# A change to a kernel

A Trainium2 kernel in raw Bass. Each change is traced through the code before it is run; then its result is given, and at the end why.

## The inputs

From the reference program:

~~~python
kernel_name = 'mk_adj_resnorm_d4_adj_r2_bdc6b2'
~~~

The reference program's inputs, by name, type and shape:

~~~text
x: float32 [128, 128, 256]
adj: float32 [128, 128]
L0_gnn_b: float32 [128]
L1_gnn_weight: float32 [256, 256]
L1_gnn_bias: float32 [256]
L2_gnn_w_qkv: float32 [256, 768]
L2_gnn_w_proj: float32 [256, 256]
L2_gnn_b_proj: float32 [256]
L2_gnn_ln_gamma: float32 [256]
L2_gnn_ln_beta: float32 [256]
L3_gnn_Wq: float32 [256, 256]
L3_gnn_bq: float32 [256]
L3_gnn_Wk: float32 [256, 256]
L3_gnn_bk: float32 [256]
L3_gnn_Wv: float32 [256, 256]
L3_gnn_bv: float32 [256]
L3_gnn_Wo: float32 [256, 256]
L3_gnn_bo: float32 [256]
~~~

## The kernel

This version passes the check below.

~~~python
from contextlib import ExitStack
import concourse.bass as bass
from concourse import mybir
F32 = mybir.dt.float32
F32R = mybir.dt.float32r
ALU = mybir.AluOpType
ACT = mybir.ActivationFunctionType
AX_X = mybir.AxisListType.X
P = 128
PAIR = 2
HEADS = 8
NEG_BIG = -1e30
FAR = 3e38
LN_EPS = 1e-5
LAG = {"L0": 0, "L1": 1, "a": 2, "a_tail": 3, "a_out": 4, "c": 5, "c_tail": 6}
LAST_LAG = 7
USES = [
    ("yT", "L1", 0), ("pv_c", "c_tail", 1), ("xT_c", "c", 0),
    ("q_c", "c", 0), ("k_c", "c", 1), ("proj_c", "c_tail", 0), ("v_c", "c", 1),
    ("h1", "L1", 0),
    ("A0", "L0", 1), ("pv_a", "a_tail", 0), ("xT_a", "a", 1),
    ("q_a", "a", 1), ("k_a", "a", 0), ("proj_a", "a_tail", 1), ("v_a", "a", 0),
]
NAMES = [u for u, _, _ in USES]
def gnn_stack_kernel(nc, x, adj, b0, w1, b1, wqkv2, wp2, bp2, gam2, bet2,
                     wq3, bq3, wk3, bk3, wv3, bv3, wo3, bo3, out):
    B, N, D = x.shape
    HD = D // HEADS
    DC = D // P
    GROUPS = B // PAIR
    SCALE = float(HD) ** -0.5
    PERIOD = 2
    HEAD_TURNS = 4
    assert N == P and HD == 32 and DC == 2 and GROUPS % PERIOD == 0
    x_v = x.rearrange("(g b) m d -> g m b d", b=PAIR)
    out_v = out.rearrange("(g b) m d -> g m b d", b=PAIR)
    with ExitStack() as ctx:
        def sb(name, shape):
            return ctx.enter_context(nc.sbuf_tensor(name, shape, F32))
        def halves(name, shape):
            return tuple(ctx.enter_context(nc.sbuf_tensor(f"{name}_{half}", shape, F32R))
                         for half in ("upper", "lower"))
        def ps(name, shape):
            return ctx.enter_context(nc.psum_tensor(name, shape, F32))
        def sem(name):
            return ctx.enter_context(nc.semaphore(name))
        ident = sb("ident", [P, P])
        adj_sb = sb("adj_sb", [P, N])
        adjT = sb("adjT", [P, N])
        w1_sb = halves("w1", [P, DC, D])
        wqkv_sb = {L: halves(f"wqkv_{L}", [P, DC, 3 * D]) for L in "ac"}
        wo_sb = {L: halves(f"wo_{L}", [P, DC, D]) for L in "ac"}
        b0_col = sb("b0_col", [P, 1])
        bq_col = sb("bq_col", [P, DC])
        bk_col = sb("bk_col", [P, DC])
        bv_col = sb("bv_col", [P, DC])
        bv_wide = sb("bv_wide", [P, DC, P])
        b1_row = sb("b1_row", [P, D])
        bp2_row = sb("bp2_row", [P, D])
        gam_row = sb("gam_row", [P, D])
        bet_row = sb("bet_row", [P, D])
        bo_row = sb("bo_row", [P, D])
        neg_half = sb("neg_half", [P, PAIR])
        ones = sb("ones", [P, P])
        bias = {"a": sb("bias_a", [P, N]), "c": sb("bias_c", [P, N])}
        x0 = sb("x0", [P, 2, PAIR, D])
        t0 = sb("t0", [P, PAIR, D])
        mx0 = sb("mx0", [P, PAIR])
        r0 = sb("r0", [P, PAIR])
        x1 = sb("x1", [P, 2, PAIR, D])
        x1b = sb("x1b", [P, PAIR, D])
        yT = halves("yT", [P, PAIR, DC, N])
        h1 = sb("h1_sb", [P, PAIR, D])
        x2 = sb("x2", [P, 2, PAIR, D])
        x2b = sb("x2b", [P, 2, PAIR, D])
        o_sb = sb("o_sb", [P, PAIR, D])
        ox = sb("ox", [P, PAIR, D])
        w_ln = sb("w_ln", [P, PAIR, D])
        h2 = sb("h2", [P, PAIR, D])
        x3 = sb("x3", [P, 2, PAIR, D])
        x3b = sb("x3b", [P, 2, PAIR, D])
        h3 = sb("h3", [P, PAIR, D])
        out_sb = sb("out_sb", [P, 2, PAIR, D])
        xin = {"a": x2, "c": x3}
        xT, qT, kT, v, nt, E, nmax, esum, rinv = ({} for _ in range(9))
        for L in "ac":
            xT[L] = halves(f"xT_{L}", [P, DC, PAIR * N])
            qT[L] = sb(f"qT_{L}_sb", [P, DC, PAIR * N])
            kT[L] = sb(f"kT_{L}_sb", [P, DC, PAIR * N])
            v[L] = sb(f"v_{L}_sb", [P, PAIR, D])
            nt[L] = sb(f"nt_{L}_sb", [P, PAIR, HEADS, N])
            E[L] = sb(f"E_{L}_sb", [P, PAIR, HEADS, N])
            nmax[L] = sb(f"nmax_{L}", [P, PAIR, HEADS])
            esum[L] = sb(f"esum_{L}", [P, PAIR, HEADS])
            rinv[L] = sb(f"rinv_{L}", [P, PAIR, HEADS])
        pT = [[sb(f"pT_sb{u}{b}", [P, 4, N]) for b in range(PAIR)] for u in range(2)]
        oT = halves("oT", [P, PAIR, DC, N])
        SPLIT = {"xT_a": xT["a"], "xT_c": xT["c"], "yT": yT, "pv_a": oT, "pv_c": oT}
        gate = sb("gate", [P, 1])
        gate_m = sb("gate_m", [P, 4])
        NORMS = ("n0", "n1", "ni", "no", "nc")
        st = {n: sb(f"st_{n}", [P, PAIR, 6]) for n in NORMS}
        mv = {n: sb(f"mv_{n}", [P, PAIR, 2]) for n in NORMS}
        ve = {n: sb(f"ve_{n}", [P, PAIR]) for n in NORMS}
        rstd = {n: sb(f"rstd_{n}", [P, PAIR]) for n in NORMS}
        S = ps("S", [P, 4, 512])
        PT = [ps(f"PT{c}", [P, 4, N]) for c in range(2)]
        GB = [ps(f"GB{k}", [P, 512]) for k in range(2)]
        s_adj = sem("adj_loaded")
        s_b0 = sem("b0_loaded")
        s_small = sem("small_constants_loaded")
        s_ident = sem("ident_made")
        s_ones = sem("ones_made")
        s_half = sem("neg_half_made")
        s_setup = sem("setup_vector")
        s_adjT = sem("adjT_done")
        s_adjTc = sem("adjT_copied")
        s_bvwo = sem("bvwo_done")
        s_ready = sem("constants_ready")
        x_loaded = [sem(f"x_loaded{p}") for p in range(2)]
        stored = [sem(f"stored{p}") for p in range(2)]
        done = {u: sem(f"{u}_done") for u in NAMES}
        drained = {u: sem(f"{u}_drained") for u in NAMES}
        upper_made = {u: sem(f"{u}_upper") for u in SPLIT}
        s_wcopied = sem("weight_upper")
        s_wsplit = sem("weight_split")
        s_whole = [sem(f"weight_loaded{n}") for n in range(7)]
        r0_made = sem("r0_made")
        mx0_made = sem("mx0_made")
        t0_made = sem("t0_made")
        x1_made = sem("x1_made")
        x1b_made = sem("x1b_made")
        x2_made = sem("x2_made")
        x2b_made = sem("x2b_made")
        ox_made = sem("ox_made")
        w_made = sem("w_made")
        h2_made = sem("h2_made")
        x3_made = sem("x3_made")
        x3b_made = sem("x3b_made")
        out_made = sem("out_made")
        xin_made = {"a": x2_made, "c": x3_made}
        s_done = {L: sem(f"scores_{L}_done") for L in "ac"}
        masked, exped, inverted, normed, pT_done, pT_copied = ({} for _ in range(6))
        for L in "ac":
            masked[L] = sem(f"masked_{L}")
            exped[L] = sem(f"exped_{L}")
            inverted[L] = sem(f"inverted_{L}")
            normed[L] = sem(f"normed_{L}")
            pT_done[L] = [sem(f"pT_{L}_done{c}") for c in range(2)]
            pT_copied[L] = [sem(f"pT_{L}_copied{c}") for c in range(2)]
        stats_made = {n: sem(f"stats_{n}") for n in NORMS}
        aggr_made = {n: sem(f"aggr_{n}") for n in NORMS}
        var_made = {n: sem(f"var_{n}") for n in NORMS}
        rstd_made = {n: sem(f"rstd_{n}") for n in NORMS}
        def runs(stage, rep):
            return 0 <= rep - LAG[stage] < GROUPS
        def engine_program(eng, body):
            for i in range(PERIOD * HEAD_TURNS):
                body(i, i)
            with eng.Fori(HEAD_TURNS, GROUPS // PERIOD) as turn:
                for p in range(PERIOD):
                    body(turn * PERIOD + p, PERIOD * HEAD_TURNS + p)
            for i in range(GROUPS, GROUPS + LAST_LAG):
                body(i, i)
        def unit_head(u, n):
            return n // 2 * 4 + 2 * u + n % 2
        def bank(use):
            return GB[USES[NAMES.index(use)][2]]
        def wait_bank(pe, use, i, rep):
            n = rep * len(USES) + NAMES.index(use)
            for m in range(n - 1, -1, -1):
                before, stage, k = USES[m % len(USES)]
                then = m // len(USES)
                if k == USES[NAMES.index(use)][2] and runs(stage, then):
                    pe.wait_ge(drained[before], i - (rep - then) - LAG[stage] + 1)
                    return
        block = ctx.enter_context(nc.Block())
        def columns(pair, n):
            return tuple(w[:, :, n * D:(n + 1) * D] for w in pair)
        def staged(tile, at, n):
            flat = tile[:, :, :, :].rearrange("p b h n -> p (b h n)")
            return flat[:, at:at + DC * n].rearrange("p (c n) -> p c n", c=DC)
        W = DC * D
        wo3_sb = staged(E["c"], W, D)
        BY_UNIT = (wo3, wp2)
        SPLIT_WEIGHTS = [
            (w1, staged(nt["c"], 0, D), w1_sb),
            (wqkv2, staged(nt["a"], 0, 3 * D), wqkv_sb["a"]),
            (wp2, staged(nt["c"], W, D), wo_sb["a"]),
            (wq3, staged(nt["c"], 2 * W, D), columns(wqkv_sb["c"], 0)),
            (wk3, staged(nt["c"], 3 * W, D), columns(wqkv_sb["c"], 1)),
            (wv3, staged(E["c"], 0, D), columns(wqkv_sb["c"], 2)),
            (wo3, wo3_sb, wo_sb["c"]),
        ]
        EVERY_WEIGHT = len(SPLIT_WEIGHTS)
        ROWS = [(b1, b1_row), (bp2, bp2_row), (gam2, gam_row), (bet2, bet_row), (bo3, bo_row)]
        N_SMALL_DMAS = 2 * DC + 2 * DC + len(ROWS)
        def whole_loaded(n):
            return 16 * DC if SPLIT_WEIGHTS[n][0] in BY_UNIT else 16
        @block.sync
        def _(sp):
            sp.dma_start(adj_sb[:, :], adj).then_inc(s_adj, 16)
            sp.dma_start(b0_col[:, :], b0.rearrange("(p o) -> p o", o=1)).then_inc(s_b0, 16)
            def load_weight(n):
                src, whole, _ = SPLIT_WEIGHTS[n]
                if src in BY_UNIT:
                    for c in range(DC):
                        sp.dma_start(whole[c * P // 2:(c + 1) * P // 2, :, :],
                                     src[c * P:(c + 1) * P, :].rearrange("(u p) n -> p u n", p=P // 2)
                                     ).then_inc(s_whole[n], 16)
                else:
                    sp.dma_start(whole, src.rearrange("(c p) n -> p c n", p=P)).then_inc(s_whole[n], 16)
            def load_small():
                for src, dst in ROWS:
                    sp.dma_start(dst[:, :],
                                 src.rearrange("(o n) -> o n", o=1).to_broadcast([P, D])).then_inc(s_small, 16)
                for c in range(DC):
                    for u in range(2):
                        sp.dma_start(bv_col[c * P // 2:(c + 1) * P // 2, u:u + 1],
                                     bv3[(2 * c + u) * P // 2:(2 * c + u + 1) * P // 2]
                                     .rearrange("(p o) -> p o", o=1)).then_inc(s_small, 16)
                for dst, src in ((bq_col, bq3), (bk_col, bk3)):
                    for c in range(DC):
                        sp.dma_start(dst[:, c:c + 1],
                                     src[c * P:(c + 1) * P].rearrange("(p o) -> p o", o=1)).then_inc(s_small, 16)
            def body(i, rep):
                p = rep % 2
                if runs("L0", rep):
                    g = i
                    if rep >= 2:
                        sp.wait_ge(t0_made, 2 * (g - 1))
                    sp.dma_start(x0[:, p, :, :], x_v[g]).then_inc(x_loaded[p], 16)
                if rep == 0:
                    load_weight(0)
                if rep == 1:
                    load_weight(1)
                    load_small()
                    for n in range(2, EVERY_WEIGHT):
                        load_weight(n)
                if 0 <= rep - LAST_LAG < GROUPS:
                    g = i - LAST_LAG
                    sp.wait_ge(out_made, 2 * (g + 1))
                    q = (rep - LAST_LAG) % 2
                    sp.dma_start(out_v[g], out_sb[:, q, :, :]).then_inc(stored[q], 16)
            engine_program(sp, body)
            for p in range(2):
                sp.wait_ge(stored[p], 16 * GROUPS // 2)
        @block.tensor
        def _(pe):
            pe.wait_ge(s_ident, 2)
            pe.wait_ge(s_adj, 16)
            pe.transpose(PT[1][:, 0, :], adj_sb[:, :], ident[:, :]).then_inc(s_adjT, 1)
            pe.wait_ge(s_adjTc, 1)
            def bias_through_projection():
                pe.wait_ge(s_setup, DC)
                pe.wait_ge(s_whole[EVERY_WEIGHT - 1], whole_loaded(EVERY_WEIGHT - 1))
                for c in range(DC):
                    last = pe.matmul(PT[0][:, 0:2, :], bv_wide[:, c, :], wo3_sb[:, c, :],
                                     start=(c == 0), stop=(c == DC - 1))
                last.then_inc(s_bvwo, 1)
            def transpose_input(L, i, rep):
                if not runs(L, rep):
                    return
                g, p = i - LAG[L], (rep - LAG[L]) % 2
                o = bank(f"xT_{L}")
                wait_bank(pe, f"xT_{L}", i, rep)
                pe.wait_ge(xin_made[L], 2 * (g + 1))
                for c in range(DC):
                    for b in range(PAIR):
                        n = c * PAIR + b
                        last = pe.transpose(o[:, n * N:(n + 1) * N], xin[L][:, p, b, c * P:(c + 1) * P],
                                            ident[:, :])
                last.then_inc(done[f"xT_{L}"], 1)
            def queries(L, i, rep):
                project_T("q", 0, L, i, rep)
            def keys(L, i, rep):
                project_T("k", 1, L, i, rep)
            def project_T(what, n, L, i, rep):
                if not runs(L, rep):
                    return
                w = columns(wqkv_sb[L], n)
                o = bank(f"{what}_{L}")
                wait_bank(pe, f"{what}_{L}", i, rep)
                g = i - LAG[L]
                pe.wait_ge(upper_made[f"xT_{L}"], g + 1)
                for m in range(DC):
                    for part, (s, x) in enumerate(((0, 0), (1, 0), (0, 1))):
                        if m == 0 and part == 2:
                            pe.wait_ge(drained[f"xT_{L}"], g + 1)
                        for c in range(DC):
                            last = pe.matmul(o[:, m * PAIR * N:(m + 1) * PAIR * N],
                                             w[s][:, c, m * P:(m + 1) * P], xT[L][x][:, c, :],
                                             start=(part == 0 and c == 0), stop=(part == 2 and c == DC - 1))
                last.then_inc(done[f"{what}_{L}"], 1)
            def rows_product(o, data, w, lower, value):
                for b in range(PAIR):
                    for part, (x, s) in enumerate(((0, 0), (0, 1), (1, 0))):
                        if b == 0 and part == 2:
                            pe.wait_ge(lower, value)
                        for c in range(DC):
                            last = pe.matmul(o[:, b * D:(b + 1) * D], data(x, b, c), w[s][:, c, :],
                                             start=(part == 0 and c == 0), stop=(part == 2 and c == DC - 1))
                return last
            def project_v(L, i, rep):
                if not runs(L, rep):
                    return
                wait_bank(pe, f"v_{L}", i, rep)
                rows_product(bank(f"v_{L}"), lambda x, b, c: xT[L][x][:, c, b * N:(b + 1) * N],
                             columns(wqkv_sb[L], 2), drained[f"xT_{L}"],
                             i - LAG[L] + 1).then_inc(done[f"v_{L}"], 1)
            def scores(L, u, b, stage, i, rep):
                if not runs(stage, rep):
                    return
                g = i - LAG[stage]
                if (u, b) == (0, 0):
                    pe.wait_ge(drained[f"q_{L}"], g + 1)
                    pe.wait_ge(drained[f"k_{L}"], g + 1)
                if b == 0:
                    M, other, back = ("a", "a_tail", 0) if L == "c" else ("c", "c", u)
                    if runs(other, rep - back):
                        pe.wait_ge(masked[M], 2 * (i - back - LAG[other]) + u + 1)
                    elif rep - LAG[stage] >= 1:
                        pe.wait_ge(masked[L], 2 * (g - 1) + u + 1)
                for c in range(DC):
                    for r in (2 * u, 2 * u + 1):
                        rows = slice(32 * r, 32 * r + 32)
                        n = (b * DC + c) * N
                        last = pe.matmul(S[:, r, n:n + N], qT[L][rows, c, b * N:(b + 1) * N],
                                         kT[L][rows, c, b * N:(b + 1) * N], start=True, stop=True)
                if b == 1:
                    last.then_inc(s_done[L], 1)
            def turn(L, u, b, i, rep):
                stage = f"{L}_tail"
                if not runs(stage, rep):
                    return
                g = i - LAG[stage]
                pe.wait_ge(normed[L], 2 * g + u + 1)
                M, back = ("c", 0) if L == "a" else ("a", 1)
                if u == 1:
                    pe.wait_ge(pT_copied[L][b], 2 * g + 1)
                elif runs(f"{M}_tail", rep - back):
                    pe.wait_ge(pT_copied[M][b], 2 * (i - back - LAG[f"{M}_tail"] + 1))
                elif rep - LAG[stage] >= 1:
                    pe.wait_ge(pT_copied[L][b], 2 * g)
                for n in range(4):
                    last = pe.transpose(PT[b][:, n, :], E[L][:, u, 4 * b + n, :], ident[:, :])
                last.then_inc(pT_done[L][b], 1)
            def values(L, u, b, i, rep):
                stage = f"{L}_tail"
                if not runs(stage, rep):
                    return
                g = i - LAG[stage]
                if (u, b) == (0, 0):
                    wait_bank(pe, f"pv_{L}", i, rep)
                    pe.wait_ge(drained[f"v_{L}"], g + 1)
                pe.wait_ge(pT_copied[L][b], 2 * g + u + 1)
                o = bank(f"pv_{L}")
                at = (b * DC + u) * N
                for n in range(4):
                    h = unit_head(u, n)
                    last = pe.matmul(o[32 * n:32 * n + 32, at:at + N], v[L][:, b, h * HD:(h + 1) * HD],
                                     pT[u][b][:, n, :], start=True, stop=True)
                if (u, b) == (1, PAIR - 1):
                    last.then_inc(done[f"pv_{L}"], 1)
            def project_out(L, i, rep):
                stage = f"{L}_tail"
                if not runs(stage, rep):
                    return
                g = i - LAG[stage]
                wait_bank(pe, f"proj_{L}", i, rep)
                pe.wait_ge(upper_made[f"pv_{L}"], g + 1)
                rows_product(bank(f"proj_{L}"), lambda x, b, c: oT[x][:, b, c, :], wo_sb[L],
                             drained[f"pv_{L}"], g + 1).then_inc(done[f"proj_{L}"], 1)
            def l1_neighbours(i, rep):
                if not runs("L1", rep):
                    return
                g, p = i - LAG["L1"], (rep - LAG["L1"]) % 2
                o = bank("yT")
                wait_bank(pe, "yT", i, rep)
                pe.wait_ge(x1_made, 2 * (g + 1))
                for b in range(PAIR):
                    for c in range(DC):
                        n = b * DC + c
                        last = pe.matmul(o[:, n * N:(n + 1) * N], x1[:, p, b, c * P:(c + 1) * P], adjT[:, :],
                                         start=True, stop=True)
                last.then_inc(done["yT"], 1)
            def l1_weight(i, rep):
                if not runs("L1", rep):
                    return
                g = i - LAG["L1"]
                wait_bank(pe, "h1", i, rep)
                pe.wait_ge(upper_made["yT"], g + 1)
                rows_product(bank("h1"), lambda x, b, c: yT[x][:, b, c, :], w1_sb,
                             drained["yT"], g + 1).then_inc(done["h1"], 1)
            def l0_product(i, rep):
                if not runs("L0", rep):
                    return
                p = rep % 2
                o = bank("A0")
                wait_bank(pe, "A0", i, rep)
                loads = (i - p) // 2 + 1 if isinstance(i, int) else None
                pe.wait_ge(x_loaded[p], 16 * loads if loads is not None else (i - p) * 8 + 16)
                pe.matmul(o[:, :], adjT[:, :], x0[:, p, :, :], start=True, stop=True).then_inc(done["A0"], 1)
            def body(i, rep):
                if rep == LAG["L1"]:
                    pe.wait_ge(s_wsplit, 1)
                if rep == LAG["a"]:
                    pe.wait_ge(s_wsplit, 2)
                    bias_through_projection()
                if rep == LAG["a_tail"]:
                    pe.wait_ge(s_ready, 1)
                for L, filler in (("c", l1_neighbours), ("a", l0_product)):
                    turn(L, 0, 0, i, rep)
                    filler(i, rep)
                    turn(L, 0, 1, i, rep)
                    values(L, 0, 0, i, rep)
                    turn(L, 1, 0, i, rep)
                    turn(L, 1, 1, i, rep)
                    values(L, 0, 1, i, rep)
                    transpose_input(L, i, rep)
                    values(L, 1, 0, i, rep)
                    M, stage = ("a", "a_tail") if L == "c" else ("c", "c")
                    values(L, 1, 1, i, rep)
                    scores(M, 1, 0, stage, i, rep)
                    scores(M, 1, 1, stage, i, rep)
                    queries(L, i, rep)
                    keys(L, i, rep)
                    project_out(L, i, rep)
                    project_v(L, i, rep)
                    if L == "c":
                        l1_weight(i, rep)
                    scores(L, 0, 0, L, i, rep)
                    scores(L, 0, 1, L, i, rep)
            engine_program(pe, body)
        @block.scalar
        def _(act):
            def split_weights(first, end):
                for n in range(first, end):
                    _, whole, dst = SPLIT_WEIGHTS[n]
                    act.wait_ge(s_whole[n], whole_loaded(n))
                    act.copy(dst[0][:, :, :], whole).then_inc(s_wcopied, 1)
            split_weights(0, 1)
            def upper_half(use, stage, i, rep):
                if not runs(stage, rep):
                    return
                g = i - LAG[stage]
                act.wait_ge(done[use], g + 1)
                dst = SPLIT[use][0]
                act.copy(dst[:, :, :] if len(dst.shape) == 3 else dst[:, :, :, :],
                         bank(use)[:, :]).then_inc(upper_made[use], 1)
            def drain_q(L, i, rep):
                if not runs(L, rep):
                    return
                g = i - LAG[L]
                o = bank(f"q_{L}")
                act.wait_ge(done[f"q_{L}"], g + 1)
                if L == "a":
                    act.mul(qT[L][:, :, :], o[:, :], SCALE).then_inc(drained["q_a"], 1)
                else:
                    for c in range(DC):
                        last = act.activation(qT[L][:, c, :], o[:, c * PAIR * N:(c + 1) * PAIR * N],
                                              ACT.Identity, scale=SCALE, bias=bq_col[:, c:c + 1])
                    last.then_inc(drained["q_c"], 1)
            def drain_v(L, i, rep):
                if not runs(L, rep):
                    return
                g = i - LAG[L]
                act.wait_ge(done[f"v_{L}"], g + 1)
                act.copy(v[L][:, :, :], bank(f"v_{L}")[:, :]).then_inc(drained[f"v_{L}"], 1)
            def exps(L, u, part, stage, i, rep):
                if not runs(stage, rep):
                    return
                g = i - LAG[stage]
                if part == 0:
                    act.wait_ge(masked[L], 2 * g + u + 1)
                    if rep - LAG[stage] >= 1:
                        for b in range(PAIR):
                            act.wait_ge(pT_done[L][b], 2 * (g - 1) + u + 1)
                        act.wait_ge(inverted[L], 2 * (g - 1) + u + 1)
                for h in range(4 * part, 4 * part + 4):
                    last = act.activation(E[L][:, u, h, :], nt[L][:, u, h, :], ACT.Exp, scale=-1.0,
                                          bias=nmax[L][:, u, h:h + 1], accum_out=esum[L][:, u, h:h + 1])
                if part == 1:
                    last.then_inc(exped[L], 1)
            def drain_pT(L, u, b, i, rep):
                stage = f"{L}_tail"
                if not runs(stage, rep):
                    return
                g = i - LAG[stage]
                act.wait_ge(pT_done[L][b], 2 * g + u + 1)
                act.copy(pT[u][b][:, :, :], PT[b][:, :, :]).then_inc(pT_copied[L][b], 1)
            def add_r0(i, rep):
                if not runs("L0", rep):
                    return
                p = rep % 2
                act.wait_ge(r0_made, i + 1)
                if rep >= 1:
                    act.wait_ge(x1_made, 2 * i)
                for b in range(PAIR):
                    act.activation(t0[:, b, :], x0[:, p, b, :], ACT.Identity,
                                   bias=r0[:, b:b + 1]).then_inc(t0_made, 1)
            def body(i, rep):
                if rep == LAG["a_tail"]:
                    act.wait_ge(s_ready, 1)
                for L in "ca":
                    drain_pT(L, 0, 0, i, rep)
                    drain_pT(L, 0, 1, i, rep)
                    if L == "c":
                        upper_half("yT", "L1", i, rep)
                    drain_pT(L, 1, 0, i, rep)
                    drain_pT(L, 1, 1, i, rep)
                    upper_half(f"xT_{L}", L, i, rep)
                    upper_half(f"pv_{L}", f"{L}_tail", i, rep)
                    if L == "a":
                        add_r0(i, rep)
                    M, stage = ("a", "a_tail") if L == "c" else ("c", "c")
                    exps(M, 0, 0, stage, i, rep)
                    drain_q(L, i, rep)
                    exps(M, 0, 1, stage, i, rep)
                    exps(M, 1, 0, stage, i, rep)
                    exps(M, 1, 1, stage, i, rep)
                    drain_v(L, i, rep)
                if rep == 0:
                    split_weights(1, 3)
                if rep == 1:
                    split_weights(3, EVERY_WEIGHT)
            engine_program(act, body)
        @block.vector
        def _(dve):
            dve.memset(neg_half[:, :], -0.5).then_inc(s_half, 1)
            dve.memset(ones[:, :], 1.0).then_inc(s_ones, 1)
            dve.wait_ge(s_adjT, 1)
            dve.tensor_copy(adjT[:, :], PT[1][:, 0, :]).then_inc(s_adjTc, 1)
            dve.wait_ge(s_b0, 16)
            def split_weights(first, end):
                for n in range(first, end):
                    _, whole, dst = SPLIT_WEIGHTS[n]
                    dve.wait_ge(s_whole[n], whole_loaded(n))
                    dve.wait_ge(s_wcopied, n + 1)
                    dve.tensor_tensor(dst[1][:, :, :], whole,
                                      dst[0][:, :, :].bitcast(F32), ALU.subtract).then_inc(s_wsplit, 1)
            def first_constants():
                dve.wait_ge(s_ones, 1)
                dve.wait_ge(s_small, 16 * N_SMALL_DMAS)
                dve.wait_ge(s_adj, 16)
                for c in range(DC):
                    dve.tensor_scalar(bv_wide[:, c, :], ones[:, :], bv_col[:, c:c + 1], None,
                                      ALU.mult).then_inc(s_setup, 1)
                dve.tensor_scalar(bias["a"][:, :], adj_sb[:, :], 0.0, NEG_BIG, ALU.is_equal,
                                  ALU.mult).then_inc(s_setup, 1)
                dve.tensor_scalar(bias["c"][:, :], adj_sb[:, :], -1.0, 1.0, ALU.mult, ALU.add).then_inc(s_setup, 1)
                dve.tensor_scalar(bq_col[:, :], bq_col[:, :], SCALE, None, ALU.mult).then_inc(s_setup, 1)
                dve.wait_ge(s_setup, DC + 3)
                dve.tensor_scalar(bias["c"][:, :], bias["c"][:, :], -1e9, None, ALU.mult).then_inc(s_setup, 1)
            def last_constants():
                dve.wait_ge(s_bvwo, 1)
                dve.tensor_tensor(bo_row[:, :], PT[0][:, 0:2, :].rearrange("p a n -> p (a n)"), bo_row[:, :],
                                  ALU.add).then_inc(s_setup, 1)
                dve.wait_ge(s_setup, DC + 5)
                dve.wait_ge(s_wsplit, EVERY_WEIGHT)
                dve.memset(gate[:, :], 0.0).then_inc(s_ready, 1)
                dve.wait_ge(s_ready, 1)
            def statistics(norm, src, g):
                for b in range(PAIR):
                    dve.bn_stats(st[norm][:, b, :], src[:, b, :]).then_inc(stats_made[norm], 1)
                dve.wait_ge(stats_made[norm], 2 * (g + 1))
                dve.memset(gate[:, :], 0.0)
                for b in range(PAIR):
                    dve.bn_aggr(mv[norm][:, b, :], st[norm][:, b, :]).then_inc(aggr_made[norm], 1)
                dve.wait_ge(aggr_made[norm], 2 * (g + 1))
                dve.tensor_scalar(ve[norm][:, :], mv[norm][:, :, 1], LN_EPS, None,
                                  ALU.add).then_inc(var_made[norm], 1)
            def normalise(norm, dst, src, g, made):
                dve.wait_ge(rstd_made[norm], g + 1)
                for b in range(PAIR):
                    dve.tensor_scalar(dst[:, b, :], src[:, b, :], mv[norm][:, b, 0:1], rstd[norm][:, b:b + 1],
                                      ALU.subtract, ALU.mult).then_inc(made, 1)
            def lower_half(use, stage, i, rep):
                if not runs(stage, rep):
                    return
                g = i - LAG[stage]
                dve.wait_ge(upper_made[use], g + 1)
                upper, lower = SPLIT[use]
                every = (slice(None),) * len(upper.shape)
                dve.tensor_tensor(lower[every], bank(use)[:, :], upper[every].bitcast(F32),
                                  ALU.subtract).then_inc(drained[use], 1)
            def drain_k(L, i, rep):
                if not runs(L, rep):
                    return
                g = i - LAG[L]
                o = bank(f"k_{L}")
                dve.wait_ge(done[f"k_{L}"], g + 1)
                if L == "a":
                    dve.tensor_copy(kT[L][:, :, :], o[:, :]).then_inc(drained["k_a"], 1)
                else:
                    for c in range(DC):
                        last = dve.tensor_scalar(kT[L][:, c, :], o[:, c * PAIR * N:(c + 1) * PAIR * N],
                                                 bk_col[:, c:c + 1], None, ALU.add)
                    last.then_inc(drained["k_c"], 1)
            def mask(L, u, stage, i, rep):
                if not runs(stage, rep):
                    return
                g = i - LAG[stage]
                dve.wait_ge(s_done[L], 2 * g + u + 1)
                if rep - LAG[stage] >= 1:
                    dve.wait_ge(exped[L], 2 * (g - 1) + u + 1)
                column = "ac".index(L) * 2 + u
                dve.memset(gate_m[:, column:column + 1], 0.0)
                for n in range(HEADS):
                    b, c, r = n // 4, n // 2 % 2, 2 * u + n % 2
                    at = (b * DC + c) * N
                    last = dve.tensor_tensor_reduce(nt[L][:, u, n, :], S[:, r, at:at + N], bias[L][:, :],
                                                    -1.0, FAR, ALU.add, ALU.min, nmax[L][:, u, n:n + 1])
                last.then_inc(masked[L], 1)
            def invert(L, b, stage, i, rep):
                if not runs(stage, rep):
                    return
                g = i - LAG[stage]
                dve.wait_ge(exped[L], 2 * g + b + 1)
                if rep - LAG[stage] >= 1:
                    dve.wait_ge(normed[L], 2 * (g - 1) + b + 1)
                dve.reciprocal(rinv[L][:, b, :], esum[L][:, b, :]).then_inc(inverted[L], 1)
            def l3_residual(i, rep):
                if not runs("c_tail", rep):
                    return
                g, p = i - LAG["c_tail"], (rep - LAG["c_tail"]) % 2
                dve.wait_ge(done["proj_c"], g + 1)
                dve.wait_ge(x3b_made, g + 1)
                if rep - LAG["c_tail"] >= 1:
                    dve.wait_ge(out_made, 2 * g)
                dve.tensor_tensor(h3[:, :, :], bank("proj_c")[:, :], x3b[:, p, :, :],
                                  ALU.add).then_inc(drained["proj_c"], 1)
            def l3_statistics(i, rep):
                if not runs("c_tail", rep):
                    return
                g = i - LAG["c_tail"]
                dve.wait_ge(drained["proj_c"], g + 1)
                statistics("nc", h3, g)
            def l3_out(i, rep):
                if not runs("c_tail", rep):
                    return
                g, p = i - LAG["c_tail"], (rep - LAG["c_tail"]) % 2
                if rep - LAG["c_tail"] >= 2:
                    dve.wait_ge(stored[p], (g - p) * 8)
                normalise("nc", out_sb[:, p, :, :], h3, g, out_made)
            def l1_residual(i, rep):
                if not runs("L1", rep):
                    return
                g = i - LAG["L1"]
                dve.wait_ge(done["h1"], g + 1)
                dve.wait_ge(x1b_made, g + 1)
                if rep - LAG["L1"] >= 1:
                    dve.wait_ge(x2_made, 2 * g)
                dve.tensor_tensor(h1[:, :, :], bank("h1")[:, :], x1b[:, :, :],
                                  ALU.add).then_inc(drained["h1"], 1)
            def l1_statistics(i, rep):
                if not runs("L1", rep):
                    return
                g = i - LAG["L1"]
                dve.wait_ge(drained["h1"], g + 1)
                statistics("n1", h1, g)
            def l1_out(i, rep):
                if not runs("L1", rep):
                    return
                g, p = i - LAG["L1"], (rep - LAG["L1"]) % 2
                if rep - LAG["L1"] >= 2:
                    dve.wait_ge(done["xT_a"], g - 1)
                    dve.wait_ge(x2b_made, g - 1)
                normalise("n1", x2[:, p, :, :], h1, g, x2_made)
            def l0_max(i, rep):
                if not runs("L0", rep):
                    return
                dve.wait_ge(done["A0"], i + 1)
                if rep >= 1:
                    dve.wait_ge(r0_made, i)
                dve.tensor_reduce(mx0[:, :], bank("A0")[:, :].rearrange("p (b n) -> p b n", b=PAIR),
                                  AX_X, ALU.max).then_inc(drained["A0"], 1)
                dve.wait_ge(drained["A0"], i + 1)
                if rep >= 1:
                    dve.wait_ge(t0_made, 2 * i)
                dve.tensor_scalar(r0[:, :], mx0[:, :], b0_col[:, 0:1], 0.0, ALU.add,
                                  ALU.max).then_inc(r0_made, 1)
            def l0_statistics(i, rep):
                if not runs("L0", rep):
                    return
                dve.wait_ge(t0_made, 2 * (i + 1))
                statistics("n0", t0, i)
            def l0_out(i, rep):
                if not runs("L0", rep):
                    return
                p = rep % 2
                if rep >= 2:
                    dve.wait_ge(done["yT"], i - 1)
                    dve.wait_ge(x1b_made, i - 1)
                normalise("n0", x1[:, p, :, :], t0, i, x1_made)
            def l2_bias(i, rep):
                if not runs("a_tail", rep):
                    return
                g = i - LAG["a_tail"]
                dve.wait_ge(done["proj_a"], g + 1)
                if rep - LAG["a_tail"] >= 1:
                    dve.wait_ge(w_made, 2 * g)
                    dve.wait_ge(ox_made, g)
                dve.tensor_tensor(o_sb[:, :, :],
                                  bank("proj_a")[:, :].rearrange("p (b n) -> p b n", b=PAIR),
                                  bp2_row[:, :].unsqueeze(1).to_broadcast([P, PAIR, D]),
                                  ALU.add).then_inc(drained["proj_a"], 1)
            def inner_statistics(i, rep):
                if not runs("a_tail", rep):
                    return
                g = i - LAG["a_tail"]
                dve.wait_ge(drained["proj_a"], g + 1)
                statistics("ni", o_sb, g)
            def l2_scale(i, rep):
                if not runs("a_tail", rep):
                    return
                g = i - LAG["a_tail"]
                dve.wait_ge(aggr_made["ni"], 2 * (g + 1))
                if rep - LAG["a_tail"] >= 1:
                    dve.wait_ge(h2_made, 2 * g)
                for b in range(PAIR):
                    dve.scalar_tensor_tensor(out=w_ln[:, b, :], in0=o_sb[:, b, :], scalar=mv["ni"][:, b, 0:1],
                                             in1=gam_row[:, :], op0=ALU.subtract,
                                             op1=ALU.mult).then_inc(w_made, 1)
            def l2_sum(i, rep):
                if not runs("a_out", rep):
                    return
                g = i - LAG["a_out"]
                dve.wait_ge(w_made, 2 * (g + 1))
                dve.wait_ge(rstd_made["ni"], g + 1)
                dve.wait_ge(ox_made, g + 1)
                if rep - LAG["a_out"] >= 1:
                    dve.wait_ge(x3_made, 2 * g)
                for b in range(PAIR):
                    dve.scalar_tensor_tensor(out=h2[:, b, :], in0=w_ln[:, b, :], scalar=rstd["ni"][:, b:b + 1],
                                             in1=ox[:, b, :], op0=ALU.mult, op1=ALU.add).then_inc(h2_made, 1)
            def outer_statistics(i, rep):
                if not runs("a_out", rep):
                    return
                g = i - LAG["a_out"]
                dve.wait_ge(h2_made, 2 * (g + 1))
                statistics("no", h2, g)
            def l2_out(i, rep):
                if not runs("a_out", rep):
                    return
                g, p = i - LAG["a_out"], (rep - LAG["a_out"]) % 2
                if rep - LAG["a_out"] >= 2:
                    dve.wait_ge(done["xT_c"], g - 1)
                    dve.wait_ge(x3b_made, g - 1)
                normalise("no", x3[:, p, :, :], h2, g, x3_made)
            def body(i, rep):
                lower_half("yT", "L1", i, rep)
                mask("a", 0, "a_tail", i, rep)
                lower_half("xT_c", "c", i, rep)
                lower_half("pv_c", "c_tail", i, rep)
                mask("a", 1, "a_tail", i, rep)
                l2_sum(i, rep)
                drain_k("c", i, rep)
                invert("a", 0, "a_tail", i, rep)
                l3_residual(i, rep)
                outer_statistics(i, rep)
                l1_residual(i, rep)
                invert("a", 1, "a_tail", i, rep)
                l1_statistics(i, rep)
                l3_statistics(i, rep)
                l1_out(i, rep)
                l0_max(i, rep)
                mask("c", 0, "c", i, rep)
                lower_half("xT_a", "a", i, rep)
                lower_half("pv_a", "a_tail", i, rep)
                l0_statistics(i, rep)
                mask("c", 1, "c", i, rep)
                drain_k("a", i, rep)
                l2_out(i, rep)
                invert("c", 0, "c", i, rep)
                l0_out(i, rep)
                l2_bias(i, rep)
                l3_out(i, rep)
                invert("c", 1, "c", i, rep)
                inner_statistics(i, rep)
                l2_scale(i, rep)
                if rep == 0:
                    split_weights(0, 2)
                if rep == 1:
                    first_constants()
                    split_weights(2, EVERY_WEIGHT)
                if rep == 2:
                    last_constants()
            engine_program(dve, body)
        @block.gpsimd
        def _(pool):
            pool.memset(ident[:, :], 0.0).then_inc(s_ident, 1)
            pool.wait_ge(s_ident, 1)
            pool.affine_select(out=ident[:, :], in_=ident[:, :], compare_op=ALU.not_equal, fill=1.0,
                               base=0, pattern=[[-1, P]], channel_multiplier=1).then_inc(s_ident, 1)
            pool.wait_ge(s_half, 1)
            def normalise(L, b, stage, i, rep):
                if not runs(stage, rep):
                    return
                pool.wait_ge(inverted[L], 2 * (i - LAG[stage]) + b + 1)
                pool.tensor_tensor(E[L][:, b, :, :], E[L][:, b, :, :],
                                   rinv[L][:, b, :].unsqueeze(2).to_broadcast([P, HEADS, N]),
                                   ALU.mult).then_inc(normed[L], 1)
            def add_row(dst, src, row):
                return pool.tensor_tensor(dst, src, row[:, :].unsqueeze(1).to_broadcast([P, PAIR, D]), ALU.add)
            def power(norm, stage, i, rep):
                if not runs(stage, rep):
                    return
                g = i - LAG[stage]
                pool.wait_ge(var_made[norm], g + 1)
                pool.tensor_tensor(rstd[norm][:, :], ve[norm][:, :], neg_half[:, :],
                                   ALU.pow).then_inc(rstd_made[norm], 1)
            def add_b1(i, rep):
                if not runs("L1", rep):
                    return
                g, p = i - LAG["L1"], (rep - LAG["L1"]) % 2
                pool.wait_ge(x1_made, 2 * (g + 1))
                if rep - LAG["L1"] >= 1:
                    pool.wait_ge(drained["h1"], g)
                add_row(x1b[:, :, :], x1[:, p, :, :], b1_row).then_inc(x1b_made, 1)
            def add_beta(i, rep):
                if not runs("a", rep):
                    return
                g, p = i - LAG["a"], (rep - LAG["a"]) % 2
                pool.wait_ge(x2_made, 2 * (g + 1))
                if rep - LAG["a"] >= 2:
                    pool.wait_ge(ox_made, g - 1)
                add_row(x2b[:, p, :, :], x2[:, p, :, :], bet_row).then_inc(x2b_made, 1)
            def add_bo(i, rep):
                if not runs("a_out", rep):
                    return
                g, p = i - LAG["a_out"], (rep - LAG["a_out"]) % 2
                pool.wait_ge(x3_made, 2 * (g + 1))
                if rep - LAG["a_out"] >= 2:
                    pool.wait_ge(drained["proj_c"], g - 1)
                add_row(x3b[:, p, :, :], x3[:, p, :, :], bo_row).then_inc(x3b_made, 1)
            def add_o(i, rep):
                if not runs("a_out", rep):
                    return
                g, p = i - LAG["a_out"], (rep - LAG["a_out"]) % 2
                pool.wait_ge(drained["proj_a"], g + 1)
                pool.wait_ge(x2b_made, g + 1)
                if rep - LAG["a_out"] >= 1:
                    pool.wait_ge(h2_made, 2 * g)
                pool.tensor_tensor(ox[:, :, :], o_sb[:, :, :], x2b[:, p, :, :], ALU.add).then_inc(ox_made, 1)
            def body(i, rep):
                if rep == LAG["L1"]:
                    pool.wait_ge(s_small, 16 * N_SMALL_DMAS)
                if rep == LAG["a_tail"]:
                    pool.wait_ge(s_ready, 1)
                power("ni", "a_out", i, rep)
                add_o(i, rep)
                add_b1(i, rep)
                normalise("a", 0, "a_tail", i, rep)
                power("no", "a_out", i, rep)
                normalise("a", 1, "a_tail", i, rep)
                power("n1", "L1", i, rep)
                power("nc", "c_tail", i, rep)
                add_beta(i, rep)
                power("n0", "L0", i, rep)
                normalise("c", 0, "c", i, rep)
                add_bo(i, rep)
                normalise("c", 1, "c", i, rep)
            engine_program(pool, body)
_INS = ['x', 'adj', 'L0_gnn_b', 'L1_gnn_weight', 'L1_gnn_bias', 'L2_gnn_w_qkv', 'L2_gnn_w_proj',
        'L2_gnn_b_proj', 'L2_gnn_ln_gamma', 'L2_gnn_ln_beta', 'L3_gnn_Wq', 'L3_gnn_bq', 'L3_gnn_Wk',
        'L3_gnn_bk', 'L3_gnn_Wv', 'L3_gnn_bv', 'L3_gnn_Wo', 'L3_gnn_bo']
def kernel(**inputs):
    import numpy as _np
    import concourse.bacc as _bacc
    from concourse import mybir as _mybir
    from concourse.bass_utils import run_bass_kernel_spmd as _run
    nc = _bacc.Bacc("TRN2", target_bir_lowering=False, num_devices=1)
    arrays, args = {}, []
    for name in _INS:
        a = _np.ascontiguousarray(inputs[name])
        arrays[f"in_{name}_dram"] = a
        args.append(nc.dram_tensor(f"in_{name}_dram", a.shape, _mybir.dt.from_np(a.dtype), kind="ExternalInput").ap())
    shape = inputs['x'].shape
    args.append(nc.dram_tensor("out_0_dram", shape, _mybir.dt.float32, kind="ExternalOutput").ap())
    gnn_stack_kernel(nc, *args)
    r = _run(nc, [arrays], core_ids=[0])
    return r.results[0]["out_0_dram"]
~~~

## The check

Each version is built for the chip and then run in the instruction-level simulator with its race detector on. The run must end, and the outputs must be finite and agree with the reference within bounds. A version can fail by a data race, a semaphore race, a deadlock, NaN or inf, wrong values, a read of memory that it has not written, or a refusal by the build. The simulator fills memory that was never written with NaN and refuses most reads of bytes that still belong to an earlier tile.

## Change 1, to the kernel above

~~~diff
--- before.py
+++ after.py
@@ -47,6 +47,7 @@
         ident = sb("ident", [P, P])
         adj_sb = sb("adj_sb", [P, N])
         adjT = sb("adjT", [P, N])
+        adjT_h = halves("adjT", [P, N])
         w1_sb = halves("w1", [P, DC, D])
         wqkv_sb = {L: halves(f"wqkv_{L}", [P, DC, 3 * D]) for L in "ac"}
         wo_sb = {L: halves(f"wo_{L}", [P, DC, D]) for L in "ac"}
@@ -64,6 +65,7 @@
         ones = sb("ones", [P, P])
         bias = {"a": sb("bias_a", [P, N]), "c": sb("bias_c", [P, N])}
         x0 = sb("x0", [P, 2, PAIR, D])
+        x0_h = halves("x0", [P, PAIR, D])
         t0 = sb("t0", [P, PAIR, D])
         mx0 = sb("mx0", [P, PAIR])
         r0 = sb("r0", [P, PAIR])
@@ -125,6 +127,8 @@
         s_wcopied = sem("weight_upper")
         s_wsplit = sem("weight_split")
         s_whole = [sem(f"weight_loaded{n}") for n in range(7)]
+        x0_upper = sem("x0_upper_made")
+        x0_split = sem("x0_split")
         r0_made = sem("r0_made")
         mx0_made = sem("mx0_made")
         t0_made = sem("t0_made")
@@ -229,6 +233,7 @@
                     g = i
                     if rep >= 2:
                         sp.wait_ge(t0_made, 2 * (g - 1))
+                        sp.wait_ge(x0_split, g - 1)
                     sp.dma_start(x0[:, p, :, :], x_v[g]).then_inc(x_loaded[p], 16)
                 if rep == 0:
                     load_weight(0)
@@ -250,7 +255,7 @@
             pe.wait_ge(s_ident, 2)
             pe.wait_ge(s_adj, 16)
             pe.transpose(PT[1][:, 0, :], adj_sb[:, :], ident[:, :]).then_inc(s_adjT, 1)
-            pe.wait_ge(s_adjTc, 1)
+            pe.wait_ge(s_adjTc, 3)
             def bias_through_projection():
                 pe.wait_ge(s_setup, DC)
                 pe.wait_ge(s_whole[EVERY_WEIGHT - 1], whole_loaded(EVERY_WEIGHT - 1))
@@ -395,12 +400,12 @@
             def l0_product(i, rep):
                 if not runs("L0", rep):
                     return
-                p = rep % 2
-                o = bank("A0")
                 wait_bank(pe, "A0", i, rep)
-                loads = (i - p) // 2 + 1 if isinstance(i, int) else None
-                pe.wait_ge(x_loaded[p], 16 * loads if loads is not None else (i - p) * 8 + 16)
-                pe.matmul(o[:, :], adjT[:, :], x0[:, p, :, :], start=True, stop=True).then_inc(done["A0"], 1)
+                pe.wait_ge(x0_split, i + 1)
+                for part, (a, x) in enumerate(((0, 0), (0, 1), (1, 0))):
+                    last = pe.matmul(bank("A0")[:, :], adjT_h[a][:, :], x0_h[x][:, :, :],
+                                     start=(part == 0), stop=(part == 2))
+                last.then_inc(done["A0"], 1)
             def body(i, rep):
                 if rep == LAG["L1"]:
                     pe.wait_ge(s_wsplit, 1)
@@ -411,8 +416,11 @@
                     pe.wait_ge(s_ready, 1)
                 for L, filler in (("c", l1_neighbours), ("a", l0_product)):
                     turn(L, 0, 0, i, rep)
-                    filler(i, rep)
+                    if L == "a":
+                        filler(i, rep)
                     turn(L, 0, 1, i, rep)
+                    if L == "c":
+                        filler(i, rep)
                     values(L, 0, 0, i, rep)
                     turn(L, 1, 0, i, rep)
                     turn(L, 1, 1, i, rep)
@@ -531,6 +539,11 @@
             dve.memset(ones[:, :], 1.0).then_inc(s_ones, 1)
             dve.wait_ge(s_adjT, 1)
             dve.tensor_copy(adjT[:, :], PT[1][:, 0, :]).then_inc(s_adjTc, 1)
+            dve.wait_ge(s_adjTc, 1)
+            dve.tensor_copy(adjT_h[0][:, :], adjT[:, :]).then_inc(s_adjTc, 1)
+            dve.wait_ge(s_adjTc, 2)
+            dve.tensor_tensor(adjT_h[1][:, :], adjT[:, :], adjT_h[0][:, :].bitcast(F32),
+                              ALU.subtract).then_inc(s_adjTc, 1)
             dve.wait_ge(s_b0, 16)
             def split_weights(first, end):
                 for n in range(first, end):
@@ -763,8 +776,8 @@
                 invert("a", 1, "a_tail", i, rep)
                 l1_statistics(i, rep)
                 l3_statistics(i, rep)
+                l0_max(i, rep)
                 l1_out(i, rep)
-                l0_max(i, rep)
                 mask("c", 0, "c", i, rep)
                 lower_half("xT_a", "a", i, rep)
                 lower_half("pv_a", "a_tail", i, rep)
@@ -810,6 +823,18 @@
                 pool.wait_ge(var_made[norm], g + 1)
                 pool.tensor_tensor(rstd[norm][:, :], ve[norm][:, :], neg_half[:, :],
                                    ALU.pow).then_inc(rstd_made[norm], 1)
+            def split_x0(i, rep):
+                if not runs("L0", rep):
+                    return
+                p = rep % 2
+                loads = (i - p) // 2 + 1 if isinstance(i, int) else None
+                pool.wait_ge(x_loaded[p], 16 * loads if loads is not None else (i - p) * 8 + 16)
+                if rep >= 1:
+                    pool.wait_ge(done["A0"], i)
+                pool.tensor_tensor(x0_h[0][:, :, :], x0[:, p, :, :], x0[:, p, :, :], ALU.max).then_inc(x0_upper, 1)
+                pool.wait_ge(x0_upper, i + 1)
+                pool.tensor_tensor(x0_h[1][:, :, :], x0[:, p, :, :], x0_h[0][:, :, :].bitcast(F32),
+                                   ALU.subtract).then_inc(x0_split, 1)
             def add_b1(i, rep):
                 if not runs("L1", rep):
                     return
@@ -851,6 +876,8 @@
                 power("ni", "a_out", i, rep)
                 add_o(i, rep)
                 add_b1(i, rep)
+                add_bo(i, rep)
+                split_x0(i, rep)
                 normalise("a", 0, "a_tail", i, rep)
                 power("no", "a_out", i, rep)
                 normalise("a", 1, "a_tail", i, rep)
@@ -859,7 +886,6 @@
                 add_beta(i, rep)
                 power("n0", "L0", i, rep)
                 normalise("c", 0, "c", i, rep)
-                add_bo(i, rep)
                 normalise("c", 1, "c", i, rep)
             engine_program(pool, body)
 _INS = ['x', 'adj', 'L0_gnn_b', 'L1_gnn_weight', 'L1_gnn_bias', 'L2_gnn_w_qkv', 'L2_gnn_w_proj',
~~~

### Trace

1. The diff, hunk by hunk.
- New SBUF pair `adjT_h` ([P, N] F32R, upper and lower).
- New SBUF pair `x0_h` ([P, PAIR, D] F32R, upper and lower, one slot).
- New semaphores `x0_upper` and `x0_split`.
- SP: the reload of `x0[:, p]` also waits for `x0_split >= g - 1`.
- PE setup: the `s_adjTc` wait rises from 1 to 3.
- `l0_product`: three F32R matmuls into GB[1], gated by `x0_split >= i + 1`.
- PE body: `l1_neighbours` moves after `turn("c", 0, 1)`; `l0_product` keeps its place.
- DVE setup: two more writes build `adjT_h`, each incrementing `s_adjTc`.
- DVE body: `l0_max` moves before `l1_out`.
- Pool: new `split_x0` reads `x0` and writes `x0_h`.
- Pool body: `add_bo` and `split_x0` stand after `add_b1`; the old `add_bo` call between the two c normalisations goes.

2. Do the names and the space hold? `halves("adjT")` gives `adjT_upper` and `adjT_lower`, distinct from `adjT`; the x0 names are likewise distinct. Growth is 2*512 B + 2*2048 B = 5 KiB per partition. The large tensors sum thus: constants, weights and `adjT_h` about 46 KiB, x0/x0_h/t0 10, x1/x1b 6, yT 4, h1 2, x2/x2b 8, o_sb/ox/w_ln/h2 8, x3/x3b 8, h3 2, out_sb 4, the two attention sets 52, pT 8, oT 4. That is about 162 KiB, far below the roughly 208 KiB usable that the Trainium skill's SBUF page states.

3. Are the `adjT_h` bytes ready before PE reads them? DVE writes `adjT` (value 1), waits 1, writes the upper half (2), waits 2, writes the lower half (3). PE waits 3. Only DVE increments it, in a chain closed by waits. The old reader `l1_neighbours` uses `adjT`, still covered.

4. Can the single `x0_h` slot be overwritten while in use? At i = 0 no `done["A0"]` wait is emitted, and there is no earlier reader. At i = 1 the pool waits `done["A0"] >= 1`, given by the last matmul of product 0. At i = 9 it waits 9, product 8. PE needs `x0_split >= i + 1`, incremented by the lower-half write, which itself follows the wait `x0_upper >= i + 1`. Both halves are therefore complete before the matmuls.

5. Can SP reload `x0` too early? At g = 2, slot 0 is reloaded after `t0_made >= 2` and `x0_split >= 1`, so split 0 has read it. At g = 3 the values are 4 and 2, covering split 1. In the rolled turn i = 8 requires 14 and 7. The load count in `split_x0` is the old formula: i = 0 gives 16, i = 3 gives 32, and i = 8 in the loop gives 8*8 + 16 = 80, five loads of slot 0. `add_r0` reads `x0` only after `r0_made`, which follows A0 and so the split.

6. Are the product's operands legal? The stationary part is 128 by 128, the moving part 2*256 = 512 columns, output 512 fp32, one bank. Starts are on part 0 and stop on part 2, one group in GB[1]. The pool touches only SBUF. The upper half is written as F32R, then viewed as F32 for the subtraction, the pattern the weight split uses.

7. Does the PE move stall anything? At rep 6, `turn("c", 0, 1)` needs `normed["c"] >= 1` for g = 0, made by pool at rep 5, and `pT_copied` from earlier work. ACT drains both c turns of u = 0 before `upper_half("yT")`, matching PE's new order. DVE's `lower_half("yT")` then proceeds.

8. Does `l0_max` before `l1_out` form a cycle? `l0_max` at rep 1 needs A0 number 1. PE reaches it after its c half and `turn("a", 0, 0)`, while `transpose_input("a")`, which needs `x2_made`, comes after `l0_product`. Once all stages run, the bank-1 drains in front in the same rep are `pv_c`, `k_c` and `v_c`, the first two earlier on DVE. The h1 path needs `l1_residual`'s predecessors only. Nothing there needs `l1_out` of the same rep.

9. Where may `add_bo` stand in the pool's order? It runs for `"a_out"`, lag 4, with `pool.wait_ge(x3_made, 2 * (g + 1))`. `x3_made` has one producer, `l2_out` through `normalise("no", x3[:, p, :, :], h2, g, x3_made)`, and that begins with `dve.wait_ge(rstd_made[norm], g + 1)`. `rstd_made["no"]` comes only from `power("no", "a_out", i, rep)` on pool.

10. Lags by hand. In reps 0 to 3 `runs("a_out", rep)` is false, so neither call emits anything. At rep 4, i = 4, g = 0 for all three functions. Pool order is now `power("ni")`, `add_o`, `add_b1`, `add_bo`, `split_x0`, `normalise("a", 0)`, `power("no")`. `add_bo` waits for `x3_made >= 2`. At this point `x3_made` is 0, since `l2_out` first runs in DVE's rep 4. That `l2_out` waits for `rstd_made["no"] >= 1`, whose increment sits behind the blocked pool wait. Could another rep supply it? `power("no")` at rep 3 is not emitted, and rep 5's comes later still.

11. Could the pool pass its own wait? `pool.wait_ge` holds the pool's instruction stream; the PSUM page of the Trainium skill gives the GpSimdE queue as strict FIFO. `power("no")` cannot overtake it. The ring is pool `add_bo(0)` -> DVE `l2_out(0)` -> pool `power("no", 0)` -> pool `add_bo(0)`. DVE in fact stalls even earlier: `l0_max(4)` needs `done["A0"] >= 5`, which needs `x0_split >= 5` from `split_x0(4)`, also behind `add_bo`. Before the change `add_bo` followed `power("no")`, which broke the ring.

12. Weighing. The splits, the reload wait, the operands and the space all hold, and reps 0 to 3 show no unordered access. The stall at rep 4 holds on every schedule, because it depends only on program order and semaphore values. The forecast is that pool halts on `x3_made >= 2`, DVE, PE, ACT and SP then stop behind it, and the run never ends.

Verdict before the run: it deadlocks (chance of passing: 2 in 100).

### Result

The version was refused by the build.

~~~text
AssertionError: tensor_tensor on nc.gpsimd: max with in0 dt.float32, in1 dt.float32 and out dt.float32r has no Pool-engine datapath: with a floating-point out the Pool engine runs only pow, or add, subtract and mult on floating-point inputs (neuron-cc: NCC_IBIR766 "the Pool engine only supports pow/add/subtract/mult for float TensorTensor", or NCC_IXCG966 / NCC_IXCG083 when in0 is a 32- or 64-bit integer); use nc.vector.tensor_tensor
  line 890, in _: engine_program(pool, body)
  line 163, in engine_program: body(i, i)
  line 880, in body: split_x0(i, rep)
  line 834, in split_x0: pool.tensor_tensor(x0_h[0][:, :, :], x0[:, p, :, :], x0[:, p, :, :], ALU.max).then_inc(x0_upper, 1)
~~~

## Trying a fix

The message refuses the first write of `split_x0`, the new `pool.tensor_tensor(..., ALU.max)` with float32 inputs and a float32r output: with a floating-point output a `tensor_tensor` on Pool has only pow, or add, subtract and mult on floating-point inputs. One repair is to supply the same value by a listed operation on Pool. Multiplying by the existing `ones` is exact before rounding and keeps the split there, but needs a wait on `s_ones`; the lower half already uses subtract. This refusal hides the ring of steps 9 to 11: `add_bo(4)` waits for `x3_made >= 2` before `power("no")` supplies `l2_out`. The moved `add_bo` must follow `power("no")` and everything DVE needs before `l2_out`. Its old place, after `normalise("c", 0)`, does so, since `invert("c", 0)` follows `l2_out` on DVE.

~~~diff
--- before.py
+++ after.py
@@ -808,4 +808,5 @@
                                base=0, pattern=[[-1, P]], channel_multiplier=1).then_inc(s_ident, 1)
             pool.wait_ge(s_half, 1)
+            pool.wait_ge(s_ones, 1)
             def normalise(L, b, stage, i, rep):
                 if not runs(stage, rep):
@@ -832,5 +833,7 @@
                 if rep >= 1:
                     pool.wait_ge(done["A0"], i)
-                pool.tensor_tensor(x0_h[0][:, :, :], x0[:, p, :, :], x0[:, p, :, :], ALU.max).then_inc(x0_upper, 1)
+                pool.tensor_tensor(x0_h[0][:, :, :], x0[:, p, :, :],
+                                   ones[:, 0:PAIR].unsqueeze(2).to_broadcast([P, PAIR, D]),
+                                   ALU.mult).then_inc(x0_upper, 1)
                 pool.wait_ge(x0_upper, i + 1)
                 pool.tensor_tensor(x0_h[1][:, :, :], x0[:, p, :, :], x0_h[0][:, :, :].bitcast(F32),
@@ -877,5 +880,4 @@
                 add_o(i, rep)
                 add_b1(i, rep)
-                add_bo(i, rep)
                 split_x0(i, rep)
                 normalise("a", 0, "a_tail", i, rep)
@@ -887,4 +889,5 @@
                 power("n0", "L0", i, rep)
                 normalise("c", 0, "c", i, rep)
+                add_bo(i, rep)
                 normalise("c", 1, "c", i, rep)
             engine_program(pool, body)
~~~

Mult is in the list that the message prints, and the broadcast has the form that `normalise` uses for `rinv`. The new wait orders Pool after the `ones` memset, which waits for nothing. `split_x0(i)` needs only the load and product `i - 1`, and `add_bo` again follows `power("no")`, so the ring is open. The remaining risk is another build rule for float32r operands that the first refusal hid, or a wait ring from the moved `l0_max`; neither shows in the code. Chance of passing: 86 in 100.

The patched version passed the check.

The run confirms that the build takes `ALU.mult` into float32r, and that the whole program ends with values in bounds in the simulator; it was not run on a chip. The patch cures the refusal but gives up the early place of `add_bo`. Between `power("n0")` and `normalise("c", 0)` would also follow all that `l2_out` needs. No run tested the `add_bo` or `s_ones` hunk alone, so the need for each rests on the code: the ring of steps 9 to 11 for `add_bo`, and for `s_ones` that no other wait orders the first `split_x0` after the `ones` memset.

## Why change 1 failed

The deciding rule comes from the build, which tests the operation of a Pool `tensor_tensor` against its dtypes while the instruction is emitted, before any semaphore value can matter. Before the change `l0_product` read `x0` directly, so no upper half had to be made on Pool, and the weight split made its own with `act.copy`. The product with 1.0 still writes `x0_h[0]`, so the split remains real work.

On a chip. The build refuses this version, so no program exists and nothing reaches a chip.

The trace in hindsight. Step 6 went wrong. It asks "Are the product's operands legal?", tests the matmul, and says of the new pool work that "The pool touches only SBUF" and that the F32R write and F32 view follow the weight split. Memory and dtype were looked at, the operation was not. Step 12 repeats the fault when it says that the splits and the operands all hold. `ALU.max` on `pool.tensor_tensor` is printed in the diff. Every pool `tensor_tensor` in the kernel before the change uses `ALU.mult`, `ALU.add` or `ALU.pow`, so both operations of `split_x0`, max and subtract, had no precedent on that engine and called for a check; only max is outside the rule.

Steps 9 to 11 name a second fault, which no run showed by itself. The ring follows from the code, and the patched version does not have it, since `add_bo` again stands after `power("no", "a_out", i, rep)`. Step 12 ranked that stall first as holding on every schedule, but a refusal while instructions are emitted comes before any schedule.

To carry over. When a change adds a `tensor_tensor` on the Pool engine, check the ALU operation against the dtypes of its inputs and output, apart from checking memory and shape. By this message a floating-point output allows only pow, or add, subtract and mult on floating-point inputs.
